# A change to a kernel

A Trainium2 kernel in raw Bass. Each change is traced through the code before it is run; then its result is given, and at the end why.

## The inputs

From the reference program:

~~~python
kernel_name = 'mk_lm_tower_d2_tok_ids768_r4_9e1ddc'
~~~

The reference program's inputs, by name, type and shape:

~~~text
x: int32 [8, 256]
L0_tok_quantum_params: float32 [8000, 3, 6, 2]
L0_tok_post_w: float32 [192, 6]
L0_tok_post_b: float32 [192]
L0_attn_wqkv_r: float32 [48, 144]
L0_attn_wqkv_i: float32 [48, 144]
L0_attn_wqkv_j: float32 [48, 144]
L0_attn_wqkv_k: float32 [48, 144]
L0_attn_wp_r: float32 [48, 48]
L0_attn_wp_i: float32 [48, 48]
L0_attn_wp_j: float32 [48, 48]
L0_attn_wp_k: float32 [48, 48]
L0_attn_bp: float32 [192]
L0_ffn_fc1_w: float32 [768, 192]
L0_ffn_fc1_b: float32 [768]
L0_ffn_fc2_w: float32 [192, 768]
L0_ffn_fc2_b: float32 [192]
L0_ffn_gate_pair: float32 [6, 2, 192]
L0_ffn_atom_in_w: float32 [5, 768, 192]
L0_ffn_atom_in_b: float32 [5, 768]
L0_ffn_atom_out_w: float32 [5, 192, 768]
L0_ffn_atom_out_b: float32 [5, 192]
L0_ffn_balance_bias: float32 [6, 2]
L1_ffn_router_w: float32 [192, 8]
L1_ffn_w_gate: float32 [8, 192, 192]
L1_ffn_w_up: float32 [8, 192, 192]
L1_ffn_w_down: float32 [8, 192, 192]
L1_ffn_ws_gate: float32 [192, 768]
L1_ffn_ws_up: float32 [192, 768]
L1_ffn_ws_down: float32 [768, 192]
L1_ffn_sg_w: float32 [192, 1]
L1_ffn_sg_b: float32 [1]
~~~

## The kernel

This version passes the check below. Parts that the changes do not touch are left out, as marked.

~~~python
import math
from contextlib import ExitStack
import numpy as np
import concourse.bass as bass
from concourse import mybir
from concourse.alu_op_type import AluOpType as ALU
F32 = mybir.dt.float32
F32R = mybir.dt.float32r
I32 = mybir.dt.int32
ACT = mybir.ActivationFunctionType
AX = mybir.AxisListType
P = 128
B, SEQ, D = 8, 256, 192
TPB = SEQ // P
NT = B * TPB
DA, DB = P, D - P
NQ, NL = 6, 3
NANG = NL * 2 * NQ
VOCAB = 8000
EPS = 1e-5
TWO_PI = 2.0 * math.pi
PI_SAFE = 3.1415925
ROUND = 1.5 * 2.0 ** 23
TWO_PI_HI = 6.28125
TWO_PI_LO = TWO_PI - TWO_PI_HI
EVW = 32
NBANK = 512
def angle(layer, rz, q0=0, n=NQ):
    at = (2 * layer + rz) * NQ + q0
    return slice(at, at + n)
class Chain:
    def __init__(self, eng, sem):
        self.eng, self.sem, self.n = eng, sem, 0
    def __call__(self, ins):
        self.n += 1
        ins.then_inc(self.sem, 1)
        self.eng.wait_ge(self.sem, self.n)
    def go(self, ins):
        self.n += 1
        ins.then_inc(self.sem, 1)
        return self.n
    def after(self, n):
        self.eng.wait_ge(self.sem, n)
def statistics_on_vector(eng, link, sem, buf, stage):
    H, st, mv, rstd, nmr = buf["H"], buf["st"], buf["mv"], buf["rstd"], buf["nmr"]
    for t in range(NT):
        n = link.go(eng.bn_stats(st[:, t, :], H[:, t, :]))
    for t in range(NT):
        link.after(n - NT + 1 + t)
        m = link.go(eng.bn_aggr(mv[:, t, :], st[:, t, :]))
    link.after(m)
    eng.tensor_scalar(rstd[:, :], mv[:, :, 1], EPS, None, ALU.add).then_inc(sem["var_ready"], 1)
    eng.wait_ge(sem["std_ready"], stage + 1)
    link(eng.reciprocal(rstd[:, :], rstd[:, :]))
    link(eng.scalar_tensor_tensor(nmr[:, :], mv[:, :, 0], -1.0, rstd[:, :], ALU.mult, ALU.mult))
def root_on_scalar(eng, sem, buf, stage):
    eng.wait_ge(sem["var_ready"], stage + 1)
    eng.activation(buf["rstd"][:, :], buf["rstd"][:, :], ACT.Sqrt).then_inc(sem["std_ready"], 1)
def five(eng, out, w, xa, xb, cols, stationary_is_weight):
    pairs = [(w[0], xa[:, 0, cols]), (w[1], xa[:, 0, cols]), (w[0], xa[:, 1, cols]), (w[2], xb[:, cols]), (w[3], xb[:, cols])]
    for n, (ww, xx) in enumerate(pairs):
        a, b = (ww, xx) if stationary_is_weight else (xx, ww)
        ins = eng.matmul(out, a, b, start=n == 0, stop=n == 4)
    return ins
def circuit_on_vector(eng, link, sem, buf):
# ... lines 66 to 68 left out
    R, ZM, XP, W, U, M = buf["R"], buf["ZM"], buf["XP"], buf["W"], buf["U"], buf["M"]
    E, PP, TZ, G, OZ, OX, evp = buf["E"], buf["PP"], buf["TZ"], buf["G"], buf["OZ"], buf["OX"], buf["evp"]
    def mul(o, a, b):
        link(v.tensor_tensor(o, a, b, ALU.mult))
    def add(o, a, b):
        link(v.tensor_tensor(o, a, b, ALU.add))
    def neg(o, a):
        link(v.tensor_scalar(o, a, -1.0, None, ALU.mult))
    def wide(a, shape):
        return a.broadcast_to(shape)
    link(v.memset(W[:, :, :, :], 0.0))
# ... lines 80 to 89 left out
    link(v.scalar_tensor_tensor(red[:, 1, :, :], red[:, 0, :, :], -1.0, red[:, 0, :, :], ALU.mult, ALU.min))
    v.tensor_scalar(red[:, 1, :, :], red[:, 1, :, :], math.pi / 2, None, ALU.add).then_inc(sem["angles_ready"], 1)
    v.wait_ge(sem["trig_ready"], 2)
    mul(R[:, 0, :, :], sn[:, angle(0, 0), :], cs[:, angle(0, 1), :])
# ... lines 94 to 127 left out
    def contract(q, n):
        mul(M[:, 0:2, 0:n, :], W[:, 1::-1, 0:n, :], wide(rX[:, q, :].unsqueeze(1).unsqueeze(1), [P, 2, n, T16]))
        add(U[:, 3:0:-2, 0:n, :], W[:, 0:2, 0:n, :], M[:, 0:2, 0:n, :])
        mul(M[:, 0:2, 0:n, :], W[:, 2:4, 0:n, :], wide(R[:, 1:3, q, :].unsqueeze(2), [P, 2, n, T16]))
        mul(M[:, 2:4, 0:n, :], W[:, 2:4, 0:n, :], wide(R[:, 2:4, q, :].unsqueeze(2), [P, 2, n, T16]))
        add(U[:, 0:3:2, 0:n, :], M[:, 0:4:2, 0:n, :], M[:, 1:4:2, 0:n, :])
# ... lines 134 to 144 left out
    E_I, E_Z, E_X, E_Y = (E[:, i, :, :] for i in range(4))
    X4, Y4, I4, Z4, P1, T1 = 0, 1, 2, 3, 10, 11
    def dot(o, pairs, g=0):
        for n, (a, b) in enumerate(pairs):
            mul(o if n == 0 else G[:, g, :], a, b)
            if n:
                add(o, o, G[:, g, :])
# ... lines 152 to 188 left out
    CZ = G[:, 36:40, :]
# ... lines 190 to 246 left out
NH, HD, NC = 8, 24, 4
QD = HD // NC
NU = NC + 1
HG = 4
SROW = 3 * 32 + HD
BIAS_ROWS = 2
VBLK = 32
QSIGN = [[1, -1, -1, -1], [1, 1, -1, 1], [1, 1, 1, -1], [1, -1, 1, 1]]
VSIGN = [[1, 1, 1, 1], [1, -1, 1, -1], [1, -1, -1, 1], [1, 1, -1, -1]]
LSIGN = [[1, 1, 1, 1], [-1, 1, -1, 1], [-1, 1, 1, -1], [-1, -1, 1, 1]]
NQKV = 2 * NU * P + D
NMAX, NEXP = 3, 2
BANK_MAX, BANK_EXP, BANK_AV, BANK_MISC = 0, NMAX, NMAX + NEXP, 6
VSLOT = 4
LEAD_X, LEAD_U, LEAD_V = -12, -11, -6
LAG_MAX, LAG_EXP, LAG_AV = 8, 10, 11
LAG_PAIR, LAG_OT, LAG_PROJ = 13, 20, 22
STEPS = range(LEAD_X, NH * (B - 1) + LAG_PROJ + 1)
def head_at(s, lag):
    n = s - lag
    return (n // NH, n % NH) if 0 <= n < NH * B else None
# ... lines 268 to 287 left out
def misc_uses():
    return {item: n for n, item in enumerate(item for s in STEPS for item in misc_items(s))}
def wait_misc_done(eng, sem, n):
    eng.wait_ge(sem[f"misc_free{n % 2}"], n // 2 + 1)
# ... lines 292 to 294 left out
    QK, VS, PT, OTs, ident = buf["QK"], buf["VS"], buf["PT"], buf["OTs"], buf["ident"]
# ... lines 296 to 343 left out
        ins.then_inc(sem["misc_full"], 1)
    def scores_for_max(b, h, k):
        t, cp = k // 2, k % 2
        n = 4 * (NH * b + h) + k
        if n >= NMAX:
            eng.wait_ge(sem["mx_done"], n - NMAX + 1)
        for c in (2 * cp, 2 * cp + 1):
            ins = eng.matmul(ps[:, BANK_MAX + n % NMAX, SEQ * (c % 2):SEQ * (c % 2) + SEQ],
                             QK[0:SROW, b % 2, c, h, P * t:P * t + P], QK[0:SROW, b % 2, NC, h, :],
                             start=True, stop=True)
        ins.then_inc(sem["p1_full"], 1)
    def scores_for_exp(b, h, k):
        t, cp = k // 2, k % 2
        n = 4 * (NH * b + h) + k
        if n >= NEXP:
            eng.wait_ge(sem["exp_done"], n - NEXP + 1)
        eng.matmul(ps[:, BANK_EXP + n % NEXP, :], QK[0:SROW + BIAS_ROWS, b % 2, NC, h, P * t:P * t + P],
                   QK[0:SROW + BIAS_ROWS, b % 2, 2 * cp:2 * cp + 2, h, :], start=True, stop=True).then_inc(sem["p2_full"], 1)
# ... lines 362 to 374 left out
    eng.wait_ge(sem["wqkv_ready"], 1)
# ... lines 376 to 403 left out
    VS, PT, OTs, HL = buf["VS"], buf["PT"], buf["OTs"], buf["HL"]
# ... lines 405 to 408 left out
            eng.wait_ge(sem["misc_full"], n + 1)
        if kind == "x":
            if b:
                eng.wait_ge(sem["misc_full"], use[("v", b - 1)] + 1)
# ... lines 413 to 430 left out
    def exponentials(b, h, k):
        t, cp = k // 2, k % 2
        m = NH * b + h
        n = 4 * m + k
        eng.wait_ge(sem["p2_full"], n + 1)
        if m >= 2 and k == 0:
            eng.wait_ge(sem["av_full"], m - 1)
        eng.activation(PT[:, m % 2, t, 2 * cp:2 * cp + 2, :].rearrange("p c n -> p (c n)"), ps[:, BANK_EXP + n % NEXP, :],
                       ACT.Exp, scale=float(HD) ** -0.5).then_inc(sem["exp_done"], 1)
    def copy_out(b, h):
        n = NH * b + h
        eng.wait_ge(sem["av_full"], n + 1)
        if n >= 4:
            m = n - 4
            eng.wait_ge(sem["misc_full"], use[("pair", m // NH, m % NH // 2)] + 1)
        eng.activation(OTs[:, h % 4, :], ps[:, BANK_AV, 0:SEQ], ACT.Copy).then_inc(sem["av_out"], 1)
# ... lines 447 to 462 left out
def attention_on_vector(nc, eng, link, sem, buf, ps):
    use = misc_uses()
    H, HL = buf["H"], buf["HL"]
    hi_seen = [0]
    def hi(n=1):
        hi_seen[0] += n
        eng.wait_ge(sem["hi_ready"], hi_seen[0])
    def normalize(b):
        if b >= 2:
            eng.wait_ge(sem["misc_full"], use[("x", b - 2)] + 1)
        for t in range(TPB):
            k = TPB * b + t
            ins = eng.tensor_scalar(buf["xn"][:, b % 2, t, :], H[:, k, :], buf["rstd"][:, k:k + 1], buf["nmr"][:, k:k + 1],
                                    ALU.mult, ALU.add)
            if t < TPB - 1:
                link(ins)
            else:
                ins.then_inc(sem["xn_ready"], 1)
    def do_misc(item):
# ... lines 482 to 493 left out
        elif kind == "pair":
            k = item[2]
            eng.wait_ge(sem["misc_full"], n + 1)
            G = misc.rearrange("p (g e) -> p g e", e=8)
            link(eng.reciprocal(buf["rec"][:, :], G[:, 0:64:NC, QD]))
            link(eng.tensor_tensor(buf["rs"][:, :, :, :], buf["rec"][:, :].rearrange("p (k c) -> p k c", c=NC).unsqueeze(3).broadcast_to([P, 4, NC, NC]),
                                   buf["vsign"][:, :, :].unsqueeze(1).broadcast_to([P, 4, NC, NC]), ALU.mult))
            TM = buf["TM"]
            eng.tensor_tensor(TM[:, :, :, :, :].rearrange("p c k a e -> p k c a e"),
                              G[:, :, 0:QD].rearrange("p (k c a) e -> p k c a e", c=NC, a=NC),
                              buf["rs"][:, :, :, :].unsqueeze(4).broadcast_to([P, 4, NC, NC, QD]), ALU.mult).then_inc(free, 1)
            wait_misc_done(eng, sem, n)
            T0, T1, T2, T3 = (TM[:, c, :, :, :] for c in range(NC))
# ... lines 507 to 510 left out
            if b and k == 0:
                eng.wait_ge(sem["misc_full"], use[("ot", b - 1)] + 1)
            dst = buf["o"][:, :, 2 * HD * k:2 * HD * k + 2 * HD].rearrange("p t (h a e) -> p h t a e", h=2, a=NC)
            m = lambda a: a.rearrange("p (h t) a e -> p h t a e", h=2)
            eng.tensor_tensor(dst, m(T0), m(T3[:, :, ::-1, :]), ALU.add).then_inc(sem["o_ready"], 1)
            eng.wait_ge(sem["o_ready"], 4 * b + k + 1)
        elif kind == "max":
            eng.wait_ge(sem["misc_full"], n + 1)
            if b:
                eng.wait_ge(sem["nm_in"], 32 * b)
            M = NC * NH
            eng.tensor_scalar(buf["nm"][0:M, 0, :], misc[0:M, 0:SEQ], -1.0, None, ALU.mult).then_inc(sem["nm_ready"], 1)
            eng.wait_ge(sem["nm_ready"], b + 1)
            eng.scalar_tensor_tensor(buf["nm"][0:M, 1, :], misc[0:M, 0:SEQ], -1.0, buf["nm"][0:M, 0, :].bitcast(F32),
                                     ALU.mult, ALU.subtract).then_inc(free, 1)
        elif kind == "proj":
            eng.wait_ge(sem["misc_full"], n + 1)
            eng.wait_ge(sem["bp_added"], b + 1)
            dst = H[:, TPB * b:TPB * b + TPB, :]
            eng.tensor_tensor(dst, misc[:, 0:TPB * D].rearrange("p (t d) -> p t d", t=TPB), dst, ALU.add).then_inc(free, 1)
    def maximum(b, h, k):
        t, cp = k // 2, k % 2
        n = 4 * (NH * b + h) + k
        if b >= 2 and h == 0 and k == 0:
            eng.wait_ge(sem["misc_full"], use[("max", b - 2)] + 1)
        eng.wait_ge(sem["p1_full"], n + 1)
        eng.reduce_max(buf["mx"][:, b % 2, t, :].rearrange("p (c h) -> p c h", h=NH)[:, 2 * cp:2 * cp + 2, h],
                       ps[:, BANK_MAX + n % NMAX, :].rearrange("p (c n) -> p c n", c=2), AX.X).then_inc(sem["mx_done"], 1)
# ... lines 539 to 553 left out
def attention_on_sync(nc, eng, sem, buf):
    use = misc_uses()
    QK, HL, nm = buf["QK"], buf["HL"], buf["nm"]
    eng.wait_ge(sem["qk_clear"], 2)
    for s in STEPS:
        if ("max", (s - LAG_MAX) // NH) in misc_items(s):
# ... lines 560 to 562 left out
            if b >= 2:
                eng.wait_ge(sem["p2_full"], 4 * NH * (b - 1))
            for k in range(2):
                eng.dma_start(QK[SROW + k:SROW + k + 1, b % 2, 0:NC, :, :].bitcast(F32),
                              nm[0:NC * NH, k, :].bitcast(F32)).then_inc(sem["nm_in"], 16)
        n = s - LAG_EXP + 2 * NH - 1
        b, j = n // NH, n % NH // 2
# ... lines 570 to 573 left out
                eng.wait_ge(sem["p2_full"], 4 * (NH * (b - 2) + 2 * j + 2))
# ... lines 575 to 578 left out
GT = 4
NG = NT // GT
GW = GT * P
SPLIT = (True, False, True)
HI_BASE = (0, 2 * NG, 3 * NG)
def transposed_on_vector(eng, link, sem, buf, ps, k):
    H, xn = buf["H"], buf[f"xn{k}"]
    for t in range(NT):
        eng.tensor_scalar(xn[:, t, :], H[:, t, :], buf["rstd"][:, t:t + 1], buf["nmr"][:, t:t + 1],
                          ALU.mult, ALU.add).then_inc(sem["xt_xn"], 1)
    if SPLIT[k]:
        xa, xb = buf[f"xa{k}"], buf[f"xb{k}"]
        for g in range(NG):
            cols, bank = slice(GW * g, GW * g + GW), 2 * (g % 2)
            eng.wait_ge(sem["xt_hi"], HI_BASE[k] + 2 * (g + 1))
            eng.tensor_tensor(xa[:, 1, cols], ps[:, bank, :], xa[:, 0, cols].bitcast(F32), ALU.subtract).then_inc(sem["xt_lo"], 1)
            eng.tensor_tensor(xb[DB:P, cols], ps[0:DB, bank + 1, :], xb[0:DB, cols].bitcast(F32), ALU.subtract).then_inc(sem["xt_free"], 1)
def transposed_on_tensor(eng, sem, buf, ps, k):
    for g in range(NG):
        n, bank = NG * k + g, 2 * (g % 2)
        eng.wait_ge(sem["xt_xn"], NT * k + GT * (g + 1))
        if n >= 2:
            eng.wait_ge(sem["xt_free"], n - 1)
        for t in range(GT):
            eng.transpose(ps[:, bank, P * t:P * t + P], buf[f"xn{k}"][:, GT * g + t, 0:DA], buf["ident"][:, :])
        for t in range(GT):
            ins = eng.transpose(ps[0:DB, bank + 1, P * t:P * t + P], buf[f"xn{k}"][:, GT * g + t, DA:D], buf["ident"][:, :])
        ins.then_inc(sem["xt_full"], 1)
def transposed_on_scalar(eng, sem, buf, ps, k):
    for g in range(NG):
        cols, bank = slice(GW * g, GW * g + GW), 2 * (g % 2)
        eng.wait_ge(sem["xt_full"], NG * k + g + 1)
        if SPLIT[k]:
            eng.activation(buf[f"xa{k}"][:, 0, cols], ps[:, bank, :], ACT.Copy).then_inc(sem["xt_hi"], 1)
            eng.activation(buf[f"xb{k}"][0:DB, cols], ps[0:DB, bank + 1, :], ACT.Copy).then_inc(sem["xt_hi"], 1)
        else:
            eng.activation(buf["xtA"][:, cols], ps[:, bank, :], ACT.Copy).then_inc(sem["xt_hi"], 1)
            eng.activation(buf["xtB"][:, cols], ps[0:DB, bank + 1, :], ACT.Copy).then_inc(sem["xt_free"], 1)
def x_ready(eng, sem, k, g):
    eng.wait_ge(sem["xt_free"], NG * k + g + 1)
    eng.wait_ge(sem["xt_hi"], HI_BASE[k] + (2 if SPLIT[k] else 1) * (g + 1))
    if SPLIT[k]:
        eng.wait_ge(sem["xt_lo"], NG * (k // 2) + g + 1)
def load_runs(eng, dst, src, sem):
    eng.dma_start(dst[:, 0, :], src[0:DA, :]).then_inc(sem, 16)
    for half in range(2):
        eng.dma_start(dst[DB * half:DB * half + DB, 1, :], src[DA:D, :]).then_inc(sem, 16)
HF = 768
MF = HF // P
NCLS, NA = 6, 5
NCT = B * NCLS
LEFT = 3
def classes_of(atom):
    return slice(2 * atom, 2 * atom + 2) if atom < LEFT else slice(atom - LEFT, NCLS, 2)
def ffn0_on_sync(eng, sem, buf, io):
    wait_misc_done(eng, sem, len(misc_uses()) - 1)
    load_runs(eng, buf["w1f"], io["fc1"], sem["w1_in"])
    eng.dma_start(buf["b1"][:, :], io["fc1_b"]).then_inc(sem["b1_in"], 16)
    eng.dma_start(buf["w2"][:, :, :], io["fc2"].rearrange("(m p) d -> p m d", p=P)).then_inc(sem["w2_in"], 16)
    eng.dma_start(buf["gp"][0:NCT, :, :], io["gate_pair"]).then_inc(sem["gate_in"], 16)
    eng.dma_start(buf["bal"][0:NCT, :], io["balance"]).then_inc(sem["gate_in"], 16)
    eng.dma_start(buf["aob"][0:NCT, :, :], io["atom_out_b"]).then_inc(sem["aob_in"], 16)
    eng.dma_start(buf["ain"][:, :, 0, :], io["atom_in"][:, 0:DA, :].rearrange("a p h -> p a h")).then_inc(sem["ain_in"], 16)
    eng.dma_start(buf["ain"][0:DB + 1, :, 1, :], io["atom_in"][:, DA:D + 1, :].rearrange("a p h -> p a h")).then_inc(sem["ain_in"], 16)
    eng.dma_start(buf["aout"][:, :, :, :], io["atom_out"].rearrange("a (m p) d -> p a m d", p=P)).then_inc(sem["aout_in"], 16)
    eng.dma_start(buf["b2"][:, :], io["fc2_b"].partition_broadcast(P)).then_inc(sem["b2_in"], 16)
    for b in range(B):
        eng.dma_start(buf["hc"][NCLS * b:NCLS * b + NCLS, :], buf["H"][0:NCLS, TPB * b, :]).then_inc(sem["hc_in"], 16)
    for b in range(B):
        eng.wait_ge(sem["xt_xn"], TPB * b + 1)
        eng.dma_start(buf["xc"][NCLS * b:NCLS * b + NCLS, :], buf["xn0"][0:NCLS, TPB * b, :]).then_inc(sem["xc_in"], 16)
    eng.wait_ge(sem["cls_done"], 1)
    eng.wait_ge(sem["f0_add"], NT)
    for b in range(B):
        eng.dma_start(buf["H"][0:NCLS, TPB * b, :], buf["hc"][NCLS * b:NCLS * b + NCLS, :]).then_inc(sem["h2_in"], 16)
def ffn0_on_gpsimd(eng, link, sem, buf):
    W, wf = buf["w1"], buf["w1f"]
    eng.wait_ge(sem["w1_in"], 48)
    link(eng.tensor_copy(W[:, 0:4:2, :], wf[:, :, :]))
    eng.tensor_tensor(W[:, 1:4:2, :], wf[:, :, :], W[:, 0:4:2, :].bitcast(F32), ALU.subtract).then_inc(sem["w1_ready"], 1)
    eng.memset(buf["mh"][:, :, :, :], 0.0).then_inc(sem["mh_zero"], 1)
    eng.memset(buf["xct"][:, :, :], 1.0).then_inc(sem["xct_ones"], 1)
    eng.wait_ge(sem["b2_in"], 16)
    eng.wait_ge(sem["hc_in"], 16 * B)
    for t in range(0, NT, 2):
        eng.wait_ge(sem["xt_xn"], t + 2)
        tiles = buf["H"][:, t:t + 2, :]
        eng.tensor_tensor(tiles, tiles, buf["b2"][:, :].unsqueeze(1).broadcast_to([P, 2, D]), ALU.add).then_inc(sem["b2_added"], 1)
def ffn0_on_tensor(eng, sem, buf, ps):
    w1, w2, hid, mh, ident = buf["w1"], buf["w2"], buf["hid0"], buf["mh"], buf["ident"]
    xct = buf["xct"]
    transposed_on_tensor(eng, sem, buf, ps, 0)
    def hidden(g):
        x_ready(eng, sem, 0, g)
        for m in range(MF):
            n = MF * g + m
            if n >= 2:
                eng.wait_ge(sem["f0_act"], n - 1)
            five(eng, ps[:, 4 + n % 2, :], [w1[:, s, P * m:P * m + P] for s in range(4)], buf["xa0"], buf["xb0"],
                 slice(GW * g, GW * g + GW), True).then_inc(sem["f0_full"], 1)
    def down(g):
        eng.wait_ge(sem["f0_act"], MF * (g + 1))
        for t in range(GT):
            n = GT * g + t
            if n >= 2:
                eng.wait_ge(sem["f0_add"], n - 1)
            for m in range(MF):
                ins = eng.matmul(ps[:, 6 + n % 2, 0:D], hid[:, g % 2, m, P * t:P * t + P], w2[:, m, :],
                                 start=m == 0, stop=m == MF - 1)
            ins.then_inc(sem["f0_out"], 1)
# ... lines 689 to 692 left out
    eng.transpose(ps[:, 0, 0:NCT], buf["xc"][0:NCT, 0:DA], ident[0:NCT, 0:NCT])
    eng.transpose(ps[0:DB, 0, 64:64 + NCT], buf["xc"][0:NCT, DA:D], ident[0:NCT, 0:NCT]).then_inc(sem["xct_psum"], 1)
    hidden(1)
    eng.wait_ge(sem["xct_ready"], 2)
# ... lines 697 to 707 left out
    eng.wait_ge(sem["w2_in"], 16)
# ... lines 709 to 725 left out
    eng.activation(buf["gs"][0:NCT, 2:5], buf["gs"][0:NCT, 2:5], ACT.Sqrt).then_inc(sem["gate_root"], 1)
    eng.wait_ge(sem["gate_shift"], 1)
    eng.activation(buf["ge"][0:NCT, :], buf["gl"][0:NCT, :], ACT.Exp).then_inc(sem["gate_exp"], 1)
    eng.wait_ge(sem["b1_in"], 16)
    def gelus(g):
        for m in range(MF):
            n = MF * g + m
            eng.wait_ge(sem["f0_full"], n + 1)
            if g >= 2:
                eng.wait_ge(sem["f0_out"], GT * (g - 1))
            eng.activation(buf["hid0"][:, g % 2, m, :], ps[:, 4 + n % 2, :], ACT.Gelu, bias=buf["b1"][:, m:m + 1]).then_inc(sem["f0_act"], 1)
# ... lines 737 to 739 left out
    eng.activation(buf["xct"][:, 0, :], ps[:, 0, 0:NCT], ACT.Copy).then_inc(sem["xct_ready"], 1)
    eng.activation(buf["xct"][0:DB, 1, :], ps[0:DB, 0, 64:64 + NCT], ACT.Copy).then_inc(sem["xct_ready"], 1)
# ... lines 742 to 745 left out
        first, n = (2 * a, 2) if a < LEFT else (a - LEFT, 3)
# ... lines 747 to 754 left out
def ffn0_on_vector(eng, link, sem, buf, ps):
    wait_misc_done(eng, sem, len(misc_uses()) - 1)
    statistics_on_vector(eng, link, sem, buf, 1)
    transposed_on_vector(eng, link, sem, buf, ps, 0)
    xc, gp, gq, gs, gl, ge, gr = (buf[n] for n in ("xc", "gp", "gq", "gs", "gl", "ge", "gr"))
    C = slice(0, NCT)
# ... lines 761 to 764 left out
    link(eng.tensor_tensor(gq[C, 4, :], xc[C, :], xc[C, :], ALU.mult))
    eng.reduce_sum(gs[C, 0:5], gq[C, :, :], AX.X).then_inc(sem["gate_sq"], 1)
    eng.wait_ge(sem["gate_root"], 1)
    link(eng.tensor_scalar(gs[C, 2:5], gs[C, 2:5], 1e-12, None, ALU.max))
    link(eng.reciprocal(gs[C, 2:5], gs[C, 2:5]))
    link(eng.tensor_tensor(gl[C, :], gs[C, 0:2], gs[C, 2:4], ALU.mult))
    link(eng.scalar_tensor_tensor(gl[C, :], gl[C, :], gs[C, 4:5], buf["bal"][C, :], ALU.mult, ALU.add))
    link(eng.tensor_tensor(gr[C, 0:1], gl[C, 0:1], gl[C, 1:2], ALU.max))
    eng.tensor_scalar(gl[C, :], gl[C, :], gr[C, 0:1], None, ALU.subtract).then_inc(sem["gate_shift"], 1)
    eng.wait_ge(sem["gate_exp"], 1)
    link(eng.tensor_tensor(gr[C, 0:1], ge[C, 0:1], ge[C, 1:2], ALU.add))
# ... lines 776 to 781 left out
    def adds(g):
        for t in range(GT):
            n = GT * g + t
            eng.wait_ge(sem["f0_out"], n + 1)
            eng.wait_ge(sem["b2_added"], n // 2 + 1)
            eng.tensor_tensor(buf["H"][:, n, :], ps[:, 6 + n % 2, 0:D], buf["H"][:, n, :], ALU.add).then_inc(sem["f0_add"], 1)
    adds(0)
    adds(1)
    eng.wait_ge(sem["cand_full"], 1)
    eng.wait_ge(sem["aob_in"], 16)
    eng.wait_ge(sem["hc_in"], 16 * B)
    cand = buf["cand"]
    link(eng.tensor_tensor(cand[C, :, :], ps[C, 3, 0:2 * D].rearrange("p (r d) -> p r d", r=2), buf["aob"][C, :, :], ALU.add))
    link(eng.scalar_tensor_tensor(buf["hc"][C, :], cand[C, 0, :], gr[C, 0:1], buf["hc"][C, :], ALU.mult, ALU.add))
    eng.scalar_tensor_tensor(buf["hc"][C, :], cand[C, 1, :], gr[C, 1:2], buf["hc"][C, :], ALU.mult, ALU.add).then_inc(sem["cls_done"], 1)
    adds(2)
    adds(3)
SCW = 3 * P
def attn1_on_tensor(eng, sem, buf, ps):
    A, Bm, xn, ident = buf["xtA"], buf["xtB"], buf["xn1"], buf["ident"]
    transposed_on_tensor(eng, sem, buf, ps, 1)
    def scores(b):
        x_ready(eng, sem, 1, b // 2)
        if b >= 2:
            eng.wait_ge(sem["a1_masked"], b - 1)
        for t, (at, w) in enumerate(((0, P), (P, 2 * P))):
            rows, cols = slice(SEQ * b + P * t, SEQ * b + P * t + P), slice(SEQ * b, SEQ * b + w)
            out = ps[:, 4 + b % 2, at:at + w]
            eng.matmul(out, A[:, rows], A[:, cols], start=True, stop=False)
            ins = eng.matmul(out, Bm[:, rows], Bm[:, cols], start=False, stop=True)
        ins.then_inc(sem["a1_scores"], 1)
    scores(0)
    for b in range(B):
# ... lines 815 to 823 left out
        if b:
            eng.wait_ge(sem["a1_add"], 2 * b)
        pt = buf["pt1"][:, b % 2, :]
        eng.matmul(ps[:, 7, 0:D], pt[:, 0:P], xn[:, TPB * b, :], start=True, stop=True)
# ... lines 828 to 838 left out
        eng.wait_ge(sem["a1_pt_psum"], b + 1)
        if b >= 2:
            eng.wait_ge(sem["a1_av"], b - 1)
        eng.activation(buf["pt1"][:, b % 2, :], ps[:, 6, 0:SCW], ACT.Copy).then_inc(sem["a1_pt"], 1)
def attn1_on_vector(eng, link, sem, buf, ps):
    eng.wait_ge(sem["h2_in"], 16 * B)
    statistics_on_vector(eng, link, sem, buf, 2)
    transposed_on_vector(eng, link, sem, buf, ps, 1)
    eng.wait_ge(sem["mask_ready"], 2)
    def mask(b):
        eng.wait_ge(sem["a1_scores"], b + 1)
        if b >= 2:
            eng.wait_ge(sem["a1_exp"], 2 * (b - 1))
        eng.scalar_tensor_tensor(buf["sc1"][:, b % 2, :], ps[:, 4 + b % 2, 0:SCW], float(D) ** -0.5, buf["mask"][:, :],
                                 ALU.mult, ALU.add).then_inc(sem["a1_masked"], 1)
        eng.wait_ge(sem["a1_masked"], b + 1)
        link(eng.reduce_max(buf["m1"][:, b % 2, 0:1], buf["sc1"][:, b % 2, 0:P], AX.X))
        link(eng.reduce_max(buf["m1"][:, b % 2, 1:2], buf["sc1"][:, b % 2, P:SCW], AX.X))
        eng.tensor_scalar(buf["m1"][:, b % 2, :], buf["m1"][:, b % 2, :], -1.0, None, ALU.mult).then_inc(sem["a1_shift"], 1)
    mask(0)
    for b in range(B):
        if b + 1 < B:
            mask(b + 1)
        eng.wait_ge(sem["a1_exp"], 2 * (b + 1))
        if b:
            eng.wait_ge(sem["a1_add"], TPB * b)
        link(eng.reciprocal(buf["rec1"][:, :], buf["sum1"][:, b % 2, :]))
        eng.wait_ge(sem["a1_av"], b + 1)
        for t in range(TPB):
            h = buf["H"][:, TPB * b + t, :]
            eng.scalar_tensor_tensor(h, ps[:, 7, D * t:D * t + D], buf["rec1"][:, t:t + 1], h, ALU.mult, ALU.add).then_inc(sem["a1_add"], 1)
NE, TOPK = 8, 2
HE, HS = D, HF
HALL = NE * HE + HS
MR, MA = NE * HE // P, HALL // P
RW = NE + 2
LOROW = 32
NGATE = NE + 1
WC = HF // 2
NWC = 2 * HALL // WC
def ffn1_on_sync(eng, sem, buf, io):
    eng.wait_ge(sem["h2_in"], 16 * B)
    eng.dma_start(buf["wd"][:, :, :], io["w_down"].rearrange("(m p) d -> p m d", p=P)).then_inc(sem["wd_in"], 16)
    eng.dma_start(buf["sgb"][:, :], io["sg_b"].partition_broadcast(P)).then_inc(sem["sgb_in"], 16)
    load_runs(eng, buf["wrf"], io["router"], sem["wr_in"])
    for n in range(NWC):
        if n >= 2:
            eng.wait_ge(sem["wgu_ready"], n - 1)
        load_runs(eng, buf["wgf"][:, n % 2, :, :], io["w_gate_up"][:, WC * n:WC * n + WC], sem[f"wgu_in{n % 2}"])
def ffn1_on_gpsimd(eng, link, sem, buf, io):
    eng.wait_ge(sem["h2_in"], 16 * B)
    eng.dma_start(buf["sel"][0:2 * LOROW, :, :], io["select"]).then_inc(sem["sel_in"], 16)
    eng.memset(buf["mask"][:, :], 0.0).then_inc(sem["mask_zero"], 1)
    eng.wait_ge(sem["mask_zero"], 1)
    for k in (0, 2):
        tile = buf["mask"][:, P * k:P * k + P]
        eng.affine_select(out=tile, in_=tile, compare_op=ALU.is_ge, fill=-1e9, base=0, pattern=[[-1, P]],
                          channel_multiplier=1).then_inc(sem["mask_ready"], 1)
    eng.memset(buf["gt"][:, :].bitcast(F32), 0.0).then_inc(sem["gt_zero"], 1)
    eng.wait_ge(sem["wr_in"], 48)
    link(eng.tensor_copy(buf["wr"][:, 0:4:2, :], buf["wrf"][:, :, :]))
    eng.tensor_tensor(buf["wr"][:, 1:4:2, :], buf["wrf"][:, :, :], buf["wr"][:, 0:4:2, :].bitcast(F32), ALU.subtract).then_inc(sem["wr_ready"], 1)
    for n in range(NWC):
        eng.wait_ge(sem[f"wgu_in{n % 2}"], 48 * (n // 2 + 1))
        cols, wf, W = slice(WC * n, WC * n + WC), buf["wgf"][:, n % 2, :, :], buf["wgu"]
        link(eng.tensor_copy(W[:, 0:4:2, cols], wf))
        eng.tensor_tensor(W[:, 1:4:2, cols], wf, W[:, 0:4:2, cols].bitcast(F32), ALU.subtract).then_inc(sem["wgu_ready"], 1)
    for g in range(NG):
        for m in range(MA):
            n = MA * g + m
            eng.wait_ge(sem["f1_prod"], n + 1)
            eng.wait_ge(sem["f1_gb"], gb_count(g, m))
            if g:
                eng.wait_ge(sem["f1_out"], GT * g)
            gb = buf["gb"][:, m % 2, :] if m < MR else buf["gbs"][:, :]
            eng.tensor_tensor(buf["hid1"][:, m, :], buf["prod"][:, n % 2, :], gb, ALU.mult).then_inc(sem["f1_hid"], 1)
def gb_count(g, m):
    return (MR + 1) * g + min(m, MR) + 1
def ffn1_on_tensor(eng, sem, buf, ps):
    W, wd, hid, ident = buf["wgu"], buf["wd"], buf["hid1"], buf["ident"]
# ... lines 919 to 925 left out
    def gate_up(g, m):
        n = MA * g + m
        cols = slice(GW * g, GW * g + GW)
        if n >= 2:
            eng.wait_ge(sem["f1_silu"], n - 1)
        five(eng, ps[:, n % 2, :], [W[:, s, P * m:P * m + P] for s in range(4)], buf["xa2"], buf["xb2"], cols, True)\
            .then_inc(sem["f1_gate"], 1)
        if n >= 2:
            eng.wait_ge(sem["f1_prod"], n - 1)
        five(eng, ps[:, 2 + n % 2, :], [W[:, s, HALL + P * m:HALL + P * m + P] for s in range(4)], buf["xa2"], buf["xb2"], cols, True)\
            .then_inc(sem["f1_up"], 1)
    def spread(g, m):
        k = (MR + 1) * g + m
        if k >= 2:
            eng.wait_ge(sem["f1_gb"], k - 1)
        eng.matmul(ps[:, 4 + k % 2, :], buf["sel"][0:2 * LOROW, m, :], buf["gt"][0:2 * LOROW, GW * g:GW * g + GW],
                   start=True, stop=True).then_inc(sem["f1_spread"], 1)
    def down(g):
        for t in range(GT):
            n = GT * g + t
            if n >= 2:
                eng.wait_ge(sem["f1_add"], n - 1)
            eng.wait_ge(sem["f1_hid"], MA * (g + 1))
            for m in range(MA):
                ins = eng.matmul(ps[:, 6 + n % 2, 0:D], hid[:, m, P * t:P * t + P], wd[:, m, :], start=m == 0, stop=m == MA - 1)
            ins.then_inc(sem["f1_out"], 1)
    eng.wait_ge(sem["wd_in"], 16)
# ... lines 953 to 997 left out
def ffn1_on_vector(eng, link, sem, buf, ps):
# ... lines 999 to 1003 left out
    R = ps[:, 4, 0:NT * RW].rearrange("p (t r) -> p t r", r=RW)
# ... lines 1005 to 1024 left out
    def product(n):
        eng.wait_ge(sem["f1_up"], n + 1)
        eng.wait_ge(sem["f1_silu"], n + 1)
        if n >= 2:
            eng.wait_ge(sem["f1_hid"], n - 1)
        eng.tensor_tensor(buf["prod"][:, n % 2, :], ps[:, 2 + n % 2, :], buf["sg"][:, n % 2, :], ALU.mult).then_inc(sem["f1_prod"], 1)
# ... lines 1031 to 1043 left out
SEMS = ["ids_in", "theta_in", "angles_ready", "trig_ready", "ev_ready", "ident_zero", "ident_ready", "pw_zero", "pw_in",
# ... lines 1045 to 1056 left out
def embedding_on_tensor(eng, sem, buf, ps):
# ... lines 1058 to 1064 left out
    for c in range(4):
        eng.wait_ge(sem["evt_ready"], c + 1)
        for k in range(2):
            if c >= 2:
                eng.wait_ge(sem["h_ready"], 2 * c + k - 3)
            eng.matmul(ps[:, 1 + (2 * c + k) % 4, 0:2 * D], evt[:, c, :],
                       pw[:, 2 * k:2 * k + 2, :].rearrange("p t d -> p (t d)"), start=True, stop=True).then_inc(sem["emb_psum"], 1)
def embedding_on_scalar(eng, sem, buf, ps):
    eng.wait_ge(sem["angles_ready"], 1)
    eng.activation(buf["sn"][:, :, :], buf["red"][:, 0, :, :], ACT.Sin).then_inc(sem["trig_ready"], 1)
    eng.activation(buf["cs"][:, :, :], buf["red"][:, 1, :, :], ACT.Sin).then_inc(sem["trig_ready"], 1)
    for c in range(4):
        eng.wait_ge(sem["evt_psum"], 4)
        eng.activation(buf["evt"][:, c, :], ps[:, 0, P * c:P * c + P], ACT.Copy).then_inc(sem["evt_ready"], 1)
    for i in range(8):
        eng.wait_ge(sem["emb_psum"], i + 1)
        eng.activation(buf["H"][:, 2 * i:2 * i + 2, :].rearrange("p t d -> p (t d)"), ps[:, 1 + i % 4, 0:2 * D],
                       ACT.Copy).then_inc(sem["h_ready"], 1)
def program(nc, io, out):
    ctx = ExitStack()
    with ctx:
        def alloc(scope, buf, name, shape, dt=F32):
            buf[name] = scope.enter_context(nc.sbuf_tensor(name, shape, dt))
        sem = {n: ctx.enter_context(nc.semaphore(n)) for n in SEMS}
        buf = {}
        for name, shape, dt in (("H", [P, NT, D], F32), ("ident", [P, P], F32), ("st", [P, NT, 6], F32),
                                ("mv", [P, NT, 2], F32), ("rstd", [P, NT], F32), ("nmr", [P, NT], F32),
                                ):
            alloc(ctx, buf, name, shape, dt)
        first = ctx.enter_context(ExitStack())
        for name, shape, dt in (("wqkv", [P, 4, NQKV], F32R), ("wp", [P, 2, D], F32), ("wps", [P, 2, D], F32),
                                ("bp", [P, D], F32), ("vsign", [P, NC, NC], F32)):
            alloc(first, buf, name, shape, dt)
        with ExitStack() as scope:
            for name, shape in (("theta", [P, NT, NANG]), ("red", [P, 2, NANG, NT]), ("sn", [P, NANG, NT]),
                                ("cs", [P, NANG, NT]), ("R", [P, 5, NQ, NT]), ("ZM", [P, 4, NQ, NT]),
                                ("XP", [P, 4, NQ, NT]), ("W", [P, 4, 12, NT]), ("U", [P, 4, 12, NT]),
                                ("M", [P, 4, 12, NT]), ("E", [P, 4, 12, NT]), ("PP", [P, 3, 4, NT]),
                                ("TZ", [P, 4, NT]), ("G", [P, 48, NT]), ("OZ", [P, NQ, NT]), ("OX", [P, NQ, NT]),
                                ("evp", [P, NT, EVW]), ("evt", [P, 4, P]), ("pw", [P, 4, D]),
                                ("wf", [P, 2, NQKV]), ("wsg", [P, 2, NQKV])):
                alloc(scope, buf, name, shape)
            alloc(scope, buf, "ids", [P, NT], I32)
        with ExitStack() as scope:
            for name, shape, dt in (("QK", [P, 2, NU, NH, SEQ], F32R), ("HL", [P, 2, 2, NU, 2, SEQ], F32R),
                                    ("VS", [P, VSLOT, TPB, NH, NC, VBLK // NC], F32), ("PT", [P, 2, TPB, NC, SEQ], F32),
                                    ("OTs", [P, 4, SEQ], F32), ("o", [P, TPB, D], F32), ("ot", [P, 2 * SEQ], F32),
                                    ("TM", [P, NC, 4, NC, QD], F32), ("rec", [P, 16], F32), ("rs", [P, 4, NC, NC], F32),
                                    ("nm", [P, 2, SEQ], F32R), ("mx", [P, 2, TPB, NC * NH], F32),
                                    ("xn", [P, 2, TPB, D], F32), ("xa", [P, 2, SEQ], F32R), ("xb", [P, SEQ], F32R)):
                alloc(scope, buf, name, shape, dt)
        first.close()
        with ExitStack() as scope:
            for name, shape, dt in (("xn0", [P, NT, D], F32), ("xa0", [P, 2, NT * P], F32R), ("xb0", [P, NT * P], F32R),
                                    ("w1f", [P, 2, HF], F32), ("w1", [P, 4, HF], F32R), ("b1", [P, MF], F32),
                                    ("w2", [P, MF, D], F32), ("b2", [P, D], F32), ("hid0", [P, 2, MF, GW], F32),
                                    ("gp", [P, 2, D], F32), ("bal", [P, 2], F32), ("aob", [P, 2, D], F32),
                                    ("ain", [P, NA, 2, HF], F32), ("aout", [P, NA, MF, D], F32), ("hc", [P, D], F32),
                                    ("xc", [P, D], F32), ("xct", [P, 2, NCT], F32), ("mh", [P, NA, MF, NCT], F32),
                                    ("gq", [P, 5, D], F32), ("gs", [P, 5], F32), ("gl", [P, 2], F32), ("ge", [P, 2], F32),
                                    ("gr", [P, 3], F32), ("cand", [P, 2, D], F32)):
                alloc(scope, buf, name, shape, dt)
        for name, shape, dt in (("wgu", [P, 4, 2 * HALL], F32R), ("wd", [P, MA, D], F32), ("sel", [P, MR + 1, P], F32R),
                                ("wgf", [P, 2, 2, WC], F32), ("wrf", [P, 2, RW], F32), ("wr", [P, 4, RW], F32R),
                                ("sgb", [P, 1], F32), ("mask", [P, SCW], F32), ("gt", [P, NT * P], F32R)):
            alloc(ctx, buf, name, shape, dt)
        with ExitStack() as scope:
            for name, shape, dt in (("xn1", [P, NT, D], F32), ("xtA", [P, NT * P], F32), ("xtB", [DB, NT * P], F32),
# ... lines 1133 to 1143 left out
        ps = ctx.enter_context(nc.psum_tensor("ps", [P, 8, NBANK], F32))
        block = ctx.enter_context(nc.Block())
        @block.sync
        def _(eng):
# ... lines 1148 to 1152 left out
            for dst, name in ((buf["wp"], "wp"), (buf["wps"], "wp_sign")):
                eng.dma_start(dst[:, 0, :], io[name][0:DA, :]).then_inc(sem["wp_in"], 16)
                eng.dma_start(dst[0:DB, 1, :], io[name][DA:D, :]).then_inc(sem["wp_in"], 16)
            eng.dma_start(buf["bp"][:, :], io["bp"].partition_broadcast(P)).then_inc(sem["bp_in"], 16)
            eng.dma_start(buf["vsign"][:, :, :], io["vsign"].partition_broadcast(P)).then_inc(sem["vsign_in"], 16)
            eng.wait_ge(sem["pw_zero"], 1)
            for j in range(4):
# ... lines 1160 to 1164 left out
            eng.dma_start(out.rearrange("a (h p) d -> p (a h) d", p=P), buf["H"][:, :, :]).then_inc(sem["out_sent"], 16)
            eng.wait_ge(sem["out_sent"], 16)
        @block.gpsimd
        def _(eng):
# ... lines 1169 to 1180 left out
            link(eng.tensor_tensor(wf[:, :, :], wf[:, :, :], buf["wsg"][:, :, :], ALU.mult))
            link(eng.tensor_copy(W[:, 0:4:2, :], wf[:, :, :]))
            eng.tensor_tensor(W[:, 1:4:2, :], wf[:, :, :], W[:, 0:4:2, :].bitcast(F32), ALU.subtract).then_inc(sem["wqkv_ready"], 1)
            eng.wait_ge(sem["wp_in"], 64)
            link(eng.tensor_tensor(buf["wp"][:, 0, :], buf["wp"][:, 0, :], buf["wps"][:, 0, :], ALU.mult))
            eng.tensor_tensor(buf["wp"][0:DB, 1, :], buf["wp"][0:DB, 1, :], buf["wps"][0:DB, 1, :], ALU.mult).then_inc(sem["wp_ready"], 1)
            eng.wait_ge(sem["wqkv_ready"], 1)
            eng.wait_ge(sem["h_ready"], 8)
            for s in range(2):
                link(eng.memset(buf["QK"][:, s, :, :, :].rearrange("p u h n -> p (u h n)").bitcast(F32), 0.0))
                eng.memset(buf["QK"][96:P, s, NC, :, :].rearrange("p h n -> p (h n)").bitcast(F32), 1.0).then_inc(sem["qk_clear"], 1)
                eng.wait_ge(sem["qk_clear"], s + 1)
            VS = buf["VS"][:, :, :, :, :, :].rearrange("p s t h a e -> p (s t h a) e")
            link(eng.memset(VS, 0.0))
# ... lines 1195 to 1197 left out
            for b in range(B):
                eng.wait_ge(sem["xn_ready"], b + 1)
                tiles = buf["H"][:, TPB * b:TPB * b + TPB, :]
                eng.tensor_tensor(tiles, tiles, buf["bp"][:, :].unsqueeze(1).broadcast_to([P, TPB, D]), ALU.add).then_inc(sem["bp_added"], 1)
            ffn0_on_gpsimd(eng, link, sem, buf)
            ffn1_on_gpsimd(eng, link, sem, buf, io)
        @block.scalar
        def _(eng):
            embedding_on_scalar(eng, sem, buf, ps)
            root_on_scalar(eng, sem, buf, 0)
            eng.wait_ge(sem["vs_clear"], 1)
            attention_on_scalar(nc, eng, sem, buf, ps)
            root_on_scalar(eng, sem, buf, 1)
            ffn0_on_scalar(eng, sem, buf, ps)
            root_on_scalar(eng, sem, buf, 2)
            attn1_on_scalar(eng, sem, buf, ps)
            root_on_scalar(eng, sem, buf, 3)
            ffn1_on_scalar(eng, sem, buf, ps)
        @block.vector
        def _(eng):
            link = Chain(eng, sem["dve_step"])
            circuit_on_vector(eng, link, sem, buf)
            eng.wait_ge(sem["h_ready"], 8)
            statistics_on_vector(eng, link, sem, buf, 0)
            eng.wait_ge(sem["vsign_in"], 16)
            attention_on_vector(nc, eng, link, sem, buf, ps)
            ffn0_on_vector(eng, link, sem, buf, ps)
            attn1_on_vector(eng, link, sem, buf, ps)
            eng.wait_ge(sem["a1_add"], NT)
            ffn1_on_vector(eng, link, sem, buf, ps)
        @block.tensor
        def _(eng):
            embedding_on_tensor(eng, sem, buf, ps)
            eng.wait_ge(sem["h_ready"], 8)
            attention_on_tensor(nc, eng, sem, buf, ps)
            ffn0_on_tensor(eng, sem, buf, ps)
            attn1_on_tensor(eng, sem, buf, ps)
            ffn1_on_tensor(eng, sem, buf, ps)
def quaternion_layout(parts):
    return np.concatenate([np.concatenate([parts[r ^ c] for c in range(NC)], 1) for r in range(NC)], 0)
# ... lines 1238 to 1282 left out
def kernel(**inputs):
    import concourse.bacc as _bacc
    from concourse import mybir as _mybir
    from concourse.bass_utils import run_bass_kernel_spmd as _run
    arrays = arrange(inputs)
    nc = _bacc.Bacc("TRN2", target_bir_lowering=False, num_devices=1)
    io = {n: nc.dram_tensor("in_" + n, a.shape, _mybir.dt.from_np(a.dtype), kind="ExternalInput").ap() for n, a in arrays.items()}
    o = nc.dram_tensor("out0", (B, SEQ, D), _mybir.dt.float32, kind="ExternalOutput").ap()
    program(nc, io, o)
    r = _run(nc, [{"in_" + n: a for n, a in arrays.items()}], core_ids=[0])
    return r.results[0]["out0"]
~~~

## The check

Each version is built for the chip and then run in the instruction-level simulator with its race detector on. The run must end, and the outputs must be finite and agree with the reference within bounds. A version can fail by a data race, a semaphore race, a deadlock, NaN or inf, wrong values, a read of memory that it has not written, or a refusal by the build. The simulator fills memory that was never written with NaN and refuses most reads of bytes that still belong to an earlier tile.

## Change 1, to the kernel above

~~~diff
--- before.py
+++ after.py
@@ -41,14 +41,15 @@
         return self.n
     def after(self, n):
         self.eng.wait_ge(self.sem, n)
+def moments(eng, link, buf, tiles):
+    for t in tiles:
+        n = link.go(eng.bn_stats(buf["st"][:, t, :], buf["H"][:, t, :]))
+    for i, t in enumerate(tiles):
+        link.after(n - len(tiles) + 1 + i)
+        m = link.go(eng.bn_aggr(buf["mv"][:, t, :], buf["st"][:, t, :]))
+    link.after(m)
 def statistics_on_vector(eng, link, sem, buf, stage):
-    H, st, mv, rstd, nmr = buf["H"], buf["st"], buf["mv"], buf["rstd"], buf["nmr"]
-    for t in range(NT):
-        n = link.go(eng.bn_stats(st[:, t, :], H[:, t, :]))
-    for t in range(NT):
-        link.after(n - NT + 1 + t)
-        m = link.go(eng.bn_aggr(mv[:, t, :], st[:, t, :]))
-    link.after(m)
+    mv, rstd, nmr = buf["mv"], buf["rstd"], buf["nmr"]
     eng.tensor_scalar(rstd[:, :], mv[:, :, 1], EPS, None, ALU.add).then_inc(sem["var_ready"], 1)
     eng.wait_ge(sem["std_ready"], stage + 1)
     link(eng.reciprocal(rstd[:, :], rstd[:, :]))
@@ -528,6 +529,8 @@
             eng.wait_ge(sem["bp_added"], b + 1)
             dst = H[:, TPB * b:TPB * b + TPB, :]
             eng.tensor_tensor(dst, misc[:, 0:TPB * D].rearrange("p (t d) -> p t d", t=TPB), dst, ALU.add).then_inc(free, 1)
+            wait_misc_done(eng, sem, n)
+            moments(eng, link, buf, range(TPB * b, TPB * b + TPB))
     def maximum(b, h, k):
         t, cp = k // 2, k % 2
         n = 4 * (NH * b + h) + k
@@ -631,31 +634,35 @@
 def classes_of(atom):
     return slice(2 * atom, 2 * atom + 2) if atom < LEFT else slice(atom - LEFT, NCLS, 2)
 def ffn0_on_sync(eng, sem, buf, io):
-    wait_misc_done(eng, sem, len(misc_uses()) - 1)
+    eng.wait_ge(sem["misc_full"], misc_uses()[("v", B - 1)] + 1)
     load_runs(eng, buf["w1f"], io["fc1"], sem["w1_in"])
+    eng.dma_start(buf["w2"][:, :, :], io["fc2"].rearrange("(m p) d -> p m d", p=P)).then_inc(sem["w2_in"], 16)
+    eng.wait_ge(sem["p2_full"], 4 * NH * (B - 1))
     eng.dma_start(buf["b1"][:, :], io["fc1_b"]).then_inc(sem["b1_in"], 16)
-    eng.dma_start(buf["w2"][:, :, :], io["fc2"].rearrange("(m p) d -> p m d", p=P)).then_inc(sem["w2_in"], 16)
+    eng.dma_start(buf["b2"][:, :], io["fc2_b"].partition_broadcast(P)).then_inc(sem["b2_in"], 16)
     eng.dma_start(buf["gp"][0:NCT, :, :], io["gate_pair"]).then_inc(sem["gate_in"], 16)
     eng.dma_start(buf["bal"][0:NCT, :], io["balance"]).then_inc(sem["gate_in"], 16)
     eng.dma_start(buf["aob"][0:NCT, :, :], io["atom_out_b"]).then_inc(sem["aob_in"], 16)
     eng.dma_start(buf["ain"][:, :, 0, :], io["atom_in"][:, 0:DA, :].rearrange("a p h -> p a h")).then_inc(sem["ain_in"], 16)
     eng.dma_start(buf["ain"][0:DB + 1, :, 1, :], io["atom_in"][:, DA:D + 1, :].rearrange("a p h -> p a h")).then_inc(sem["ain_in"], 16)
+    eng.wait_ge(sem["p2_full"], 4 * NH * B)
     eng.dma_start(buf["aout"][:, :, :, :], io["atom_out"].rearrange("a (m p) d -> p a m d", p=P)).then_inc(sem["aout_in"], 16)
-    eng.dma_start(buf["b2"][:, :], io["fc2_b"].partition_broadcast(P)).then_inc(sem["b2_in"], 16)
+    wait_misc_done(eng, sem, len(misc_uses()) - 1)
     for b in range(B):
         eng.dma_start(buf["hc"][NCLS * b:NCLS * b + NCLS, :], buf["H"][0:NCLS, TPB * b, :]).then_inc(sem["hc_in"], 16)
     for b in range(B):
         eng.wait_ge(sem["xt_xn"], TPB * b + 1)
         eng.dma_start(buf["xc"][NCLS * b:NCLS * b + NCLS, :], buf["xn0"][0:NCLS, TPB * b, :]).then_inc(sem["xc_in"], 16)
     eng.wait_ge(sem["cls_done"], 1)
-    eng.wait_ge(sem["f0_add"], NT)
     for b in range(B):
+        eng.wait_ge(sem["f0_add"], TPB * b + 1)
         eng.dma_start(buf["H"][0:NCLS, TPB * b, :], buf["hc"][NCLS * b:NCLS * b + NCLS, :]).then_inc(sem["h2_in"], 16)
 def ffn0_on_gpsimd(eng, link, sem, buf):
     W, wf = buf["w1"], buf["w1f"]
     eng.wait_ge(sem["w1_in"], 48)
     link(eng.tensor_copy(W[:, 0:4:2, :], wf[:, :, :]))
     eng.tensor_tensor(W[:, 1:4:2, :], wf[:, :, :], W[:, 0:4:2, :].bitcast(F32), ALU.subtract).then_inc(sem["w1_ready"], 1)
+    wait_misc_done(eng, sem, len(misc_uses()) - 1)
     eng.memset(buf["mh"][:, :, :, :], 0.0).then_inc(sem["mh_zero"], 1)
     eng.memset(buf["xct"][:, :, :], 1.0).then_inc(sem["xct_ones"], 1)
     eng.wait_ge(sem["b2_in"], 16)
@@ -785,6 +792,9 @@
             eng.wait_ge(sem["f0_out"], n + 1)
             eng.wait_ge(sem["b2_added"], n // 2 + 1)
             eng.tensor_tensor(buf["H"][:, n, :], ps[:, 6 + n % 2, 0:D], buf["H"][:, n, :], ALU.add).then_inc(sem["f0_add"], 1)
+            if n % TPB:
+                eng.wait_ge(sem["f0_add"], n + 1)
+                moments(eng, link, buf, [n])
     adds(0)
     adds(1)
     eng.wait_ge(sem["cand_full"], 1)
@@ -842,6 +852,7 @@
         eng.activation(buf["pt1"][:, b % 2, :], ps[:, 6, 0:SCW], ACT.Copy).then_inc(sem["a1_pt"], 1)
 def attn1_on_vector(eng, link, sem, buf, ps):
     eng.wait_ge(sem["h2_in"], 16 * B)
+    moments(eng, link, buf, range(0, NT, TPB))
     statistics_on_vector(eng, link, sem, buf, 2)
     transposed_on_vector(eng, link, sem, buf, ps, 1)
     eng.wait_ge(sem["mask_ready"], 2)
@@ -867,6 +878,8 @@
         for t in range(TPB):
             h = buf["H"][:, TPB * b + t, :]
             eng.scalar_tensor_tensor(h, ps[:, 7, D * t:D * t + D], buf["rec1"][:, t:t + 1], h, ALU.mult, ALU.add).then_inc(sem["a1_add"], 1)
+        eng.wait_ge(sem["a1_add"], TPB * (b + 1))
+        moments(eng, link, buf, range(TPB * b, TPB * b + TPB))
 NE, TOPK = 8, 2
 HE, HS = D, HF
 HALL = NE * HE + HS
@@ -1092,7 +1105,8 @@
                                 ):
             alloc(ctx, buf, name, shape, dt)
         first = ctx.enter_context(ExitStack())
-        for name, shape, dt in (("wqkv", [P, 4, NQKV], F32R), ("wp", [P, 2, D], F32), ("wps", [P, 2, D], F32),
+        for name, shape, dt in (("QK", [P, 2, NU, NH, SEQ], F32R), ("VS", [P, VSLOT, TPB, NH, NC, VBLK // NC], F32),
+                                ("wqkv", [P, 4, NQKV], F32R), ("wp", [P, 2, D], F32), ("wps", [P, 2, D], F32),
                                 ("bp", [P, D], F32), ("vsign", [P, NC, NC], F32)):
             alloc(first, buf, name, shape, dt)
         with ExitStack() as scope:
@@ -1106,8 +1120,7 @@
                 alloc(scope, buf, name, shape)
             alloc(scope, buf, "ids", [P, NT], I32)
         with ExitStack() as scope:
-            for name, shape, dt in (("QK", [P, 2, NU, NH, SEQ], F32R), ("HL", [P, 2, 2, NU, 2, SEQ], F32R),
-                                    ("VS", [P, VSLOT, TPB, NH, NC, VBLK // NC], F32), ("PT", [P, 2, TPB, NC, SEQ], F32),
+            for name, shape, dt in (("HL", [P, 2, 2, NU, 2, SEQ], F32R), ("PT", [P, 2, TPB, NC, SEQ], F32),
                                     ("OTs", [P, 4, SEQ], F32), ("o", [P, TPB, D], F32), ("ot", [P, 2 * SEQ], F32),
                                     ("TM", [P, NC, 4, NC, QD], F32), ("rec", [P, 16], F32), ("rs", [P, 4, NC, NC], F32),
                                     ("nm", [P, 2, SEQ], F32R), ("mx", [P, 2, TPB, NC * NH], F32),
@@ -1115,15 +1128,22 @@
                 alloc(scope, buf, name, shape, dt)
         first.close()
         with ExitStack() as scope:
-            for name, shape, dt in (("xn0", [P, NT, D], F32), ("xa0", [P, 2, NT * P], F32R), ("xb0", [P, NT * P], F32R),
-                                    ("w1f", [P, 2, HF], F32), ("w1", [P, 4, HF], F32R), ("b1", [P, MF], F32),
-                                    ("w2", [P, MF, D], F32), ("b2", [P, D], F32), ("hid0", [P, 2, MF, GW], F32),
-                                    ("gp", [P, 2, D], F32), ("bal", [P, 2], F32), ("aob", [P, 2, D], F32),
-                                    ("ain", [P, NA, 2, HF], F32), ("aout", [P, NA, MF, D], F32), ("hc", [P, D], F32),
-                                    ("xc", [P, D], F32), ("xct", [P, 2, NCT], F32), ("mh", [P, NA, MF, NCT], F32),
-                                    ("gq", [P, 5, D], F32), ("gs", [P, 5], F32), ("gl", [P, 2], F32), ("ge", [P, 2], F32),
-                                    ("gr", [P, 3], F32), ("cand", [P, 2, D], F32)):
-                alloc(scope, buf, name, shape, dt)
+            for place, size, group in (
+                    ("first operand stack", NU * NH * SEQ,
+                     (("ain", [P, NA, 2, HF], F32), ("b1", [P, MF], F32), ("b2", [P, D], F32), ("bal", [P, 2], F32),
+                      ("gp", [P, 2, D], F32), ("aob", [P, 2, D], F32))),
+                    ("second operand stack and values", NU * NH * SEQ + VSLOT * TPB * NH * VBLK,
+                     (("aout", [P, NA, MF, D], F32), ("hid0", [P, 2, MF, GW], F32))),
+                    ("weights", 4 * NQKV, (("w1f", [P, 2, HF], F32), ("w1", [P, 4, HF], F32R), ("w2", [P, MF, D], F32))),
+                    ("the others", None,
+                     (("xn0", [P, NT, D], F32), ("xa0", [P, 2, NT * P], F32R), ("xb0", [P, NT * P], F32R), ("hc", [P, D], F32),
+                      ("xc", [P, D], F32), ("xct", [P, 2, NCT], F32), ("mh", [P, NA, MF, NCT], F32), ("gq", [P, 5, D], F32),
+                      ("gs", [P, 5], F32), ("gl", [P, 2], F32), ("ge", [P, 2], F32), ("gr", [P, 3], F32), ("cand", [P, 2, D], F32)))):
+                for name, shape, dt in group:
+                    alloc(scope, buf, name, shape, dt)
+                if size:
+                    rest = size - sum(math.prod(shape[1:]) for _, shape, _ in group)
+                    alloc(scope, buf, "behind " + place, [P, rest])
         for name, shape, dt in (("wgu", [P, 4, 2 * HALL], F32R), ("wd", [P, MA, D], F32), ("sel", [P, MR + 1, P], F32R),
                                 ("wgf", [P, 2, 2, WC], F32), ("wrf", [P, 2, RW], F32), ("wr", [P, 4, RW], F32R),
                                 ("sgb", [P, 1], F32), ("mask", [P, SCW], F32), ("gt", [P, NT * P], F32R)):
@@ -1184,8 +1204,6 @@
             eng.wait_ge(sem["wp_in"], 64)
             link(eng.tensor_tensor(buf["wp"][:, 0, :], buf["wp"][:, 0, :], buf["wps"][:, 0, :], ALU.mult))
             eng.tensor_tensor(buf["wp"][0:DB, 1, :], buf["wp"][0:DB, 1, :], buf["wps"][0:DB, 1, :], ALU.mult).then_inc(sem["wp_ready"], 1)
-            eng.wait_ge(sem["wqkv_ready"], 1)
-            eng.wait_ge(sem["h_ready"], 8)
             for s in range(2):
                 link(eng.memset(buf["QK"][:, s, :, :, :].rearrange("p u h n -> p (u h n)").bitcast(F32), 0.0))
                 eng.memset(buf["QK"][96:P, s, NC, :, :].rearrange("p h n -> p (h n)").bitcast(F32), 1.0).then_inc(sem["qk_clear"], 1)
@@ -1218,6 +1236,7 @@
             link = Chain(eng, sem["dve_step"])
             circuit_on_vector(eng, link, sem, buf)
             eng.wait_ge(sem["h_ready"], 8)
+            moments(eng, link, buf, range(NT))
             statistics_on_vector(eng, link, sem, buf, 0)
             eng.wait_ge(sem["vsign_in"], 16)
             attention_on_vector(nc, eng, link, sem, buf, ps)
~~~

### Trace

1. The hunks, in order.
- `moments(eng, link, buf, tiles)` takes the `bn_stats`/`bn_aggr` loops out of `statistics_on_vector` (`st`, `mv`, `dve_step`).
- "proj" in `do_misc`: a misc wait, then moments of tiles 2b and 2b+1.
- `ffn0_on_sync`: loads reordered behind `misc_full`, `p2_full` 224 and 256. The wait on `f0_add` NT becomes `TPB * b + 1` per DMA.
- `ffn0_on_gpsimd`: a misc wait before the `mh` and `xct` memsets.
- `adds`: moments of odd tiles.
- `attn1_on_vector`: moments of even tiles after `h2_in`, and of each finished pair.
- Allocation: QK and VS move to `first`; the ffn0 buffers are grouped, with filler tensors.
- gpsimd: waits on `wqkv_ready` and `h_ready` before the QK clear are removed.
- Vector block: `moments(range(NT))` before stage 0.

2. `moments` arithmetic. For 16 tiles `n` is the last stats count; the waits are n-15 to n, as before. For two tiles they are n-1 and n; for `[n]`, n. `link.after(m)` ends with all aggregates complete. `len(range)` is valid and the local `n` does not touch the caller's. The counts close.

3. Moments after "proj". The add increments `free`, then `wait_misc_done(eng, sem, n)` waits for this use's count, the form "pair" already uses. The definition of `free` is left out. H is complete before `bn_stats` reads it. Stage 0 read `mv` through a linked instruction long before, and `rstd`/`nmr` are untouched. All 16 tiles have moments by b=7, so stage 1 reads fresh `mv`.

4. Space, in fp32 elements per partition. The permanent part is H 3072, ident 128, st 96, mv 32, rstd 16, nmr 16 = 3360. `first` holds QK 20480, VS 2048, wqkv 5888, wp/wps/bp/vsign 976, ending at 32752. The embedding scope adds 16112: 48864, or 195456 bytes. The attention scope adds 18896: 51648, or 206592 bytes. The Trainium skill gives about 208 KiB usable, 212992 bytes. Both fit.

5. ffn0 layout from 3360, stack fashion:
- Group 1: 7680+6+192+2+384+384 = 8648, filler 1592, to 13600 (QK slot 0).
- Group 2: aout 13600–19360, hid0 19360–25504, filler 384, to 25888 (QK slot 1 and VS).
- Group 3: w1f 25888–27424, w1 –30496, w2 –31648, filler 128, to 31776 (wqkv).
- The others end near 44268.

Every filler is positive. Padding of small tensors, if any, would shift by a few elements and stay inside the fillers.

6. Do the early loads meet attention readers? w1f and w2 wait for the last "v" item's `misc_full`; the value projection is the latest of the leads x, u, v (-12, -11, -6), so wqkv is finished with. `misc_items` is left out, so the item order rests on those constants. Slot 0: `p2_full` 224 means every exp score up to b=6 has completed. The max scores of b=6 precede them (lag 0 against LAG_EXP 10) and the skill states that matmuls complete in program order. Slot 1: 256 covers b=7 likewise. hid0's VS part is written by Gelu only after `f0_full`, behind all attention matmuls. hc, mh and xct wait for the final misc item.

7. Removed gpsimd waits. QK and VS no longer share bytes with the embedding buffers, so clearing them early disturbs nothing. PT and HL do overlay wf/wsg, but their writers follow a tensor wait on `wqkv_ready`, whose producer is the last reader of wf. H additions by gpsimd follow `xn_ready`, after the vector's own `h_ready` wait. Lines 1195 to 1197 are left out. Nothing fails in the printed part.

8. Odd tiles in `adds`: for n=1 the wait is `f0_add` 2, for n=15 it is 16. The class rows go to even tiles only, so odd moments are final. Even moments follow `h2_in` 128, and the vector has waited for its last add. These values are right.

9. The relaxed DMA wait. `eng.wait_ge(sem["f0_add"], TPB * b + 1)`: b=0 waits 1, b=4 waits 9, b=7 waits 15. Tile 14 is the fifteenth add, so for H itself each DMA follows the add of its own tile. `hc` is covered by `cls_done`. For H this closes.

10. Does anything else use `h2_in` as the sign that ffn0 is over? Yes: `ffn1_on_sync`, `ffn1_on_gpsimd` and `attn1_on_vector` all start with `eng.wait_ge(sem["h2_in"], 16 * B)`. Before, 128 implied `f0_add` 16, hence `f0_out` 16 and all down matmuls finished. Now it implies only `f0_add` 15, hence `f0_out` 15. The sixteenth tile's matmuls need `f0_add` ≥ 14 (n=15, n-1) and are not covered by the wait for 15.

11. Which bytes do they read? n=15 has g=3: `hid[:, 1, m, 384:512]` and all of `w2`. hid0 half 1 is 22432–25504; w2 is 30496–31648. The later permanent buffers start again at 3360: wgu 18432 to 21792, wd 3456 to 25248, sel 1664 to 26912, wgf 1536 to 28448, wrf 20, wr 40, sgb 1 to 28509, mask 384 to 28893, gt 2048 to 30941.

So the `wd` DMA covers hid0 half 1 up to 25248, the `sel` DMA covers its last 256 elements (m=5, including columns 384:512) on partitions 0 to 63, and the `gt` memset covers w2 30496–30941.

12. Is there another order? The gpsimd block calls `ffn0_on_gpsimd` and then `ffn1_on_gpsimd` with nothing between. The last waits of the former are `xt_xn`, and `h2_in` is the only gate before the `sel` DMA; the memset of `gt` waits additionally on `mask_zero` alone. Neither carries `f0_out` 16 or `f0_add` 16. On sync, `ffn1_on_sync` again gates wd on `h2_in`; its call site is left out, but the gpsimd pair suffices. The DMA latency makes tile 15 likely to finish first in time, yet no semaphore orders it.

13. attn1 moments: `a1_add` 2(b+1) precedes the reads of each pair, and `mv` of stage 2 has already been consumed. This closes.

14. Weighing: the space, the early loads and the moments hold. The dropped `f0_add` NT wait leaves the last down matmuls (hid0, w2) unordered with the sel and wd DMAs and the gt memset. A detector that follows semaphore order should meet this on every schedule, while values would probably come out right. The forecast is a data race.

Verdict before the run: it fails with a data race (chance of passing: 8 in 100).

### Result

The version failed with a data race.

~~~text
RaceCondition: Single-core race (core 0)
WRITE(wd) without proper synchronization with prior op READ(hid0) which is PE instruction #2347, but this WRITE is only synchronized with PE instructions through #2346. The current op is SDMA packets on HWDGE queue of SP (qSPDynamicHW) engines 0,1,2,3,4,5,6,7,8,9,10,11,12,13,14,15 (#261 on engine 0).
Prior Instruction I-8243 :  PE Matmult wait:S[f0_add]>=14 out=[dt.float32@ps_set+3584:[[4096, 128], [1, 192]]] in=[dt.float32@w2_set:[[1152, 128], [1, 192]], dt.float32@hid0_set+3456:[[6144, 128], [1, 128]]] start_tensor_calc=True stop_tensor_calc=False tile_size=(128, 128) tile_position=(0, 0) 
Current Instruction I-447 :  SP DMACopy wait:S[h2_in]>=128 out=[dt.float32@wd_set:[[3456, 128], [192, 18], [1, 192]]] in=[dt.float32@in_w_down_set:[[192, 128], [24576, 18], [1, 192]]] queue=qSPDynamicHW mode=Copy oob_is_err=True cce_op=AluOpType.bypass single_packet=False ant_dge_precooked=True  update:S[wd_in]+=16
~~~

## Trying a fix

Steps 10 to 12 found this. The message's PE read, gated on `f0_add` 14, is tile 15's m=0 matmul: `hid0` offset 3456 is 3072 + 384. The SP `wd` write is gated on `h2_in` 128, which implies only `f0_add` 15.

~~~diff
--- before.py
+++ after.py
@@ -656,5 +656,5 @@
     eng.wait_ge(sem["cls_done"], 1)
     for b in range(B):
-        eng.wait_ge(sem["f0_add"], TPB * b + 1)
+        eng.wait_ge(sem["f0_add"], TPB * b + TPB)
         eng.dma_start(buf["H"][0:NCLS, TPB * b, :], buf["hc"][NCLS * b:NCLS * b + NCLS, :]).then_inc(sem["h2_in"], 16)
 def ffn0_on_gpsimd(eng, link, sem, buf):
~~~

The last H DMA now waits for `f0_add` 16, so `h2_in` 128 again implies `f0_out` 16 at all three gates, covering `wd`, `sel` and `gt`. Earlier DMAs keep pairwise waits, up to 14. Vector adds depend on none of these DMAs, so no cycle appears. Space is unchanged. The remaining risk is a hidden race in the left-out attention or ffn1 lines; the printed moments there look closed. Chance of passing: 90 in 100.

The patched version passed the check.

The pass confirms that the race on `hid0` is gone and that no other fault stops the patched version, which was not run on a chip. The patch cures the fault: `h2_in` 128 again implies `f0_add` 16. Only b=7 needs the larger count; the DMAs of b=4 to 6 give up starting before their odd tile's add. A wait on `f0_add` NT at the start of `ffn1_on_sync` and of `ffn1_on_gpsimd` is another place.

## Why change 1 failed

The deciding rule comes from the code and the message: a wait covers only what its count implies. Before the change the wait for NT before the DMA loop protected these lines, since each add waits for its own tile's `f0_out`. The Trainium skill, in "Trainium Architecture — The Big Picture", says that the engines synchronise only through semaphores, so a chip has the same hazard. DMA latency likely hides it there; not run.

The trace in hindsight. The forecast of a data race was right, and steps 10 to 12 decide it.

Recounted, these numbers hold: 3360, 32752, 16112, 18896, 44268, and `gt` ending at 30941.

Step 3 left `free` open, step 6 the order in `misc_items`, step 7 lines 1195 to 1197, and step 12 the call site of `ffn1_on_sync`. The passing run settles these for the checker only. Step 12's guess that tile 15 likely finishes first in time was not tested.

The further conflicts, the `sel` DMA with `hid0` and the `gt` memset with `w2`, follow from the code though the message names only `wd`. The patched version has neither, because both stand behind `h2_in` 128, which again implies `f0_add` 16.

To carry over. When a wait for a full count is loosened to per-tile counts before a DMA, list every consumer of that DMA's semaphore and check whether it relied on the full count to reuse other buffers' bytes, such as operands of the last tile's matmuls.
